# A change to a kernel

A Trainium2 kernel in raw Bass. Each change is traced through the code before it is run; then its result is given, and at the end why.

## The kernel

This version passes the check below. Parts that the changes do not touch are left out, as marked.

~~~python
from contextlib import ExitStack
import concourse.bass as bass
from concourse import mybir
ALU = mybir.AluOpType
AXIS = mybir.AxisListType
ACT = mybir.ActivationFunctionType
F32 = mybir.dt.float32
BF16 = mybir.dt.bfloat16
F16 = mybir.dt.float16
I32 = mybir.dt.int32
P = 128
TABLES = 0
QUAD = 4
LOAD_TILES = 5
# ... lines 15 to 53 stand in the diff
    E, F = edge.shape
    DEG = z_in.shape[0]
    KZ = DEG // P
    FULL = E // P
    REST = E - FULL * P
    NT = FULL + (REST > 0)
    NQ = -(-NT // QUAD)
    NW = N // NODE_P
    SW = SORT_WINDOWS
    LOC = NODE_P
    ROW, SUM, KEY = F + 2, F + 1, F + 1
    NTP = NQ * QUAD
    NLOAD = FULL // LOAD_TILES
    assert N == NW * NODE_P and NODE_P <= P and NW <= P and F == P and NW == SW
# ... lines 68 to 73 stand in the diff
    edges_in = [(quad0[s + 1] - quad0[s]) * QUAD * P if s + 1 < NS else E - quad0[s] * QUAD * P for s in range(NS)]
# ... lines 75 to 86 stand in the diff
        return sum(1 for c in range(min(n, FULL)) if c // LOAD_TILES % EDGE_SLOTS == slot)
    key_chunks = [(0, 0, HEAD), (0, HEAD, NTP // 2), (0, NTP // 2, NT), (1, 0, NTP // 2), (1, NTP // 2, NT)]
    KEYS = len(key_chunks)
    SRC_KEYS = 3
    assert HEAD >= SEGMENT_QUADS[0] * QUAD
    side = [[] for _ in range(NQ)]
    LAG = INDEX_RING + 2
# ... lines 94 to 103 stand in the diff
    def put(q, item):
        side[q].append(item)
# ... lines 106 to 111 stand in the diff
        put(quad0[1] + i - SRC_KEYS, ("keys", i, 0))
    for s in range(1, NS):
        put(quad0[s] - 4, ("starts", s, 0))
        put(quad0[s] - 3, ("lists", s, 0))
    backlog = [0.0, 0.0, 0.0]
    for q in range(2, NQ):
# ... lines 118 to 120 left out
        left = [x for x in todo["totals"] if x[0] == s + 1]
        if left and q >= quad0[s] + 1:
            for _ in range(min(-(-len(left) // max(1, quad0[s + 1] - 5 - q)), len(left))):
# ... lines 124 to 158 stand in the diff
        hot_dh = sb("hot_dh", [P, COUNT_RING, 2, LOC, 2], BF16)
        hot_dl = sb("hot_dl", [P, COUNT_RING, 2, NW, 2], BF16)
        dst_parts = sb("dst_parts", [P, 2, NTP], BF16)
        gate = sb("gate", [P, 2, 2 * D])
        normed = sb("normed", [P, 2, D])
        hot_w = sb("hot_w", [P, HOT_RING, 2, SW, 2], BF16)
        hot_t = sb("hot_t", [P, COUNT_RING, 2, SW, 2], BF16)
        ident = sb("ident", [P, P])
# ... lines 167 to 183 left out
        lists = sb("lists", [P, 5, SW])
        n_int = sb("n_int", [P, 2, SW], I32)
        cols = sb("cols", [P, 2])
        row_f = counts[:, 0:CMAX]
# ... lines 188 to 198 stand in the diff
        w_sb = sb("w_sb", [P, D])
        stats = sb("stats", [P, 2, 6])
        meanvar = sb("meanvar", [P, NW, 2])
# ... lines 202 to 208 stand in the diff
        ps_rank = bank[0][:, 0:SW * QUAD]
        ps_total = bank[1]
        ps_piece = [bank[2], bank[3], bank[5]]
        iota_ps = bank[4][:, 0:LOC]
        ps_in_count = bank[6][0:LOC, 0:NW]
        ps_sumT = bank[0:2]
        ps_y = bank[6:8]
# ... lines 216 to 218 left out
        s_fill_out = sem("s_fill_out")
        s_edge = [sem(f"s_edge{i}") for i in range(EDGE_SLOTS)]
        s_edge_last = sem("s_edge_last")
        s_x = [sem(f"s_x{i}") for i in range(NW // X_WINDOWS)]
# ... lines 223 to 233 stand in the diff
        s_chain = sem("s_chain")
        s_hot_t = sem("s_hot_t")
        s_snap = sem("s_snap")
        s_sumT = sem("s_sumT")
# ... lines 238 to 246 left out
        s_lists = sem("s_lists")
# ... lines 248 to 250 left out
        s_based = sem("s_based")
        s_index = sem("s_index")
# ... lines 253 to 259 stand in the diff
        s_var = sem("s_var")
        s_root = sem("s_root")
# ... lines 262 to 268 stand in the diff
        s_node = sem("s_node")
        s_y = sem("s_y")
        s_added = sem("s_added")
        def by_partition(ap):
            return ap.rearrange("(p w) d -> p w d", w=NW)
        def wait_scattered(eng, n):
            for slot in range(EDGE_SLOTS):
                if scattered(slot, n):
# ... lines 277 to 311 stand in the diff
            sp.dma_start(src_i[:, 0:FULL], src[0:FULL * P].rearrange("(p t) -> p t", p=P)).then_inc(s_src_in, 16)
            def load_edges(g):
                if g >= EDGE_SLOTS:
                    sp.wait_ge(s_scatter[g % EDGE_SLOTS], 16 * LOAD_TILES * (g // EDGE_SLOTS))
                sp.dma_start(edge_ring[:, g % EDGE_SLOTS, :, 0:F],
                             edge[0:FULL * P, :].rearrange("(p t) f -> p t f", p=P)[
                                 :, g * LOAD_TILES:(g + 1) * LOAD_TILES, :]).then_inc(s_edge[g % EDGE_SLOTS], 16)
# ... lines 319 to 323 left out
            sp.dma_start(edge_last[0:REST, 0:F], edge[FULL * P:E, :]).then_inc(s_edge_last, 16)
            for s in range(NS):
                sp.dma_start(area[s][edges_in[s]:edges_in[s] + rows_in[s], :].rearrange("(p k) f -> p (k f)", p=P),
                             fill[:, 0:ROW_GROUPS[s] * ROW]).then_inc(s_fill_out, 16)
            for k, v in enumerate((cent, vor)):
                sp.dma_start(vec_cols[0:NODE_P, k, :], v.rearrange("(p w) o -> p (w o)", w=NW)).then_inc(s_const_in, 16)
            for k, v in enumerate((w_cent, w_vor, b_cent, b_vor, b_sum)):
# ... lines 331 to 363 stand in the diff
            g.iota(pid[:, :], pattern=[[0, 1]], base=0, channel_multiplier=1,
                   allow_small_or_imprecise_dtypes=True).then_inc(s_made, 1)
            g.iota(iota_n[:, :], pattern=[[1, P]], base=0, channel_multiplier=0,
# ... lines 367 to 371 left out
            for q in range(NQ):
                pool.wait_ge(s_index, q + 1)
                for t in tiles(q):
                    c = q * QUAD + t
                    index = pos_i[:, q % INDEX_RING, t:t + 1]
                    rows = area[segment_of(q)][:, :]
                    if c < FULL:
                        load, slot, at = c // LOAD_TILES, c // LOAD_TILES % EDGE_SLOTS, c % LOAD_TILES
                        if at == 0:
                            pool.wait_ge(s_row_key, load + 1)
                        g.indirect_dma_start(rows, bass.IndirectOffsetOnAxis(index, 0), edge_ring[:, slot, at, :],
                                             None).then_inc(s_scatter[slot], 16)
                    else:
# ... lines 385 to 404 stand in the diff
            chained = [0]
            def mark(ins):
                chained[0] += 1
                ins.then_inc(s_chain, 1)
                return chained[0]
            def need(count):
                dve.wait_ge(s_chain, count)
            def link(ins):
                need(mark(ins))
# ... lines 414 to 483 left out
            def make_lists(s):
# ... lines 485 to 494 left out
                link(v.tensor_tensor_scan(ends, ones_f[:, 0:1].to_broadcast([P, SW]), many, 0.0, ALU.mult, ALU.add))
                link(v.tensor_tensor(begins, ends, many, ALU.subtract))
# ... lines 497 to 504 stand in the diff
                v.tensor_scalar(step[0:SW, 0:C], iota_c[0:SW, 0:C], cols[0:SW, 0:1], None, ALU.is_ge).then_inc(s_step, 1)
                dve.wait_ge(s_first_row, s + 1)
# ... lines 507 to 519 stand in the diff
                if c == 0:
                    dve.wait_ge(s_lists, s + 1)
                dve.wait_ge(s_piece_in[n % PIECE_SLOTS], 16 * (n // PIECE_SLOTS + 1))
                if n >= HOT_SLOTS:
                    dve.wait_ge(s_piece, n - HOT_SLOTS + 1)
                G = ROW_GROUPS[s]
                v.scalar_tensor_tensor(out=hot_n[:, n % HOT_SLOTS, 0:G, :],
                                       in0=iota_ps.unsqueeze(1).to_broadcast([P, G, LOC]),
                                       scalar=wkey[:, s % 2, c:c + 1],
                                       in1=piece_ring[:, n % PIECE_SLOTS, 0:G, KEY:ROW].to_broadcast([P, G, LOC]),
                                       op0=ALU.add, op1=ALU.is_equal).then_inc(s_hot_n, 1)
                if c >= FOLD_LAG:
                    fold(s, c - FOLD_LAG)
# ... lines 533 to 552 stand in the diff
                    dve.wait_ge(s_count, h - COUNT_RING + 1)
                hot_tiles(hot_dl[:, b, :, :, :], dst_parts[:, 1, :], h, NW)
                hot_tiles(hot_dh[:, b, :, :, :], dst_parts[:, 0, :], h, LOC).then_inc(s_hot, 1)
            def indegrees():
                dve.wait_ge(s_count, NQ)
                v.tensor_scalar(deg_i[0:LOC, :], ps_in_count, DEG - 1.0, None, ALU.min).then_inc(s_in_deg, 1)
            def stat(w):
                if w % X_WINDOWS == 0:
# ... lines 561 to 576 stand in the diff
                if w >= 2:
# ... lines 578 to 584 stand in the diff
                last.then_inc(s_pre, 1)
# ... lines 586 to 622 stand in the diff
                hot_tiles(hot_w[:, q % HOT_RING, :, :, :], src_w, q, SW).then_inc(s_hot_w, 1)
            def index(q):
                dve.wait_ge(s_pos, q + 1)
                if q >= INDEX_RING:
                    c0 = (q - INDEX_RING) * QUAD
                    for load in sorted({c // LOAD_TILES for c in range(c0, c0 + QUAD)}):
                        dve.wait_ge(s_scatter[load % EDGE_SLOTS], 16 * LOAD_TILES * (load // EDGE_SLOTS + 1))
                v.tensor_copy(pos_i[:, q % INDEX_RING, :], pos_f[:, q % 4, :]).then_inc(s_index, 1)
# ... lines 631 to 637 left out
            for q in range(NQ):
                if q + 1 < NQ:
                    hot_rows(q + 1)
                for what, s, i in side[q] + (after if q == NQ - 1 else []):
# ... lines 642 to 649 left out
                    elif what == "hist":
                        hist(s)
# ... lines 652 to 658 stand in the diff
                        indegrees()
# ... lines 660 to 674 stand in the diff
            act.wait_ge(s_cleared, 1)
            act.dma_start(src_i[0:REST, FULL:NT], src[FULL * P:E].rearrange("(p t) -> p t", t=1)).then_inc(s_src_in, 16)
            act.dma_start(dst_i[0:REST, FULL:NT], dst[FULL * P:E].rearrange("(p t) -> p t", t=1)).then_inc(s_dst_in, 16)
            def positions(q):
# ... lines 679 to 682 left out
                part = ps_rank.rearrange("p (g w t) -> p g w t", g=2, t=2)
                for t in range(QUAD):
                    last = a.activation(junk[:, t, :], part[:, t // 2, :, t % 2], ACT.Relu, bias=mark_col[:, :],
                                        accum_out=pos_f[:, q % 4, t:t + 1])
                last.then_inc(s_pos, 1)
            def row_keys(g):
                act.wait_ge(s_keys, 1 if (g + 1) * LOAD_TILES <= HEAD else SRC_KEYS)
# ... lines 690 to 712 stand in the diff
                positions(q)
                for g in range(2, NLOAD):
                    if max(0, -(-g * LOAD_TILES // QUAD) - 1) == q:
                        row_keys(g)
                if q == NQ - 2:
                    act.wait_ge(s_edge_last, 16)
# ... lines 719 to 750 stand in the diff
            def add_totals(h, hot):
                s = segment_of(h)
                if h == quad0[s] and s > 0:
                    pe.wait_ge(s_lists, s)
# ... lines 755 to 783 left out
            def rebase(q):
# ... lines 785 to 787 left out
                t_.matmul(ps_rank, unmark_b[:, :], hot, start=False, stop=True, skip_group_check=True).then_inc(s_based, 1)
            def piece(s, c):
# ... lines 790 to 817 stand in the diff
                pe.wait_ge(s_hot, h + 1)
                for t in tiles(h):
                    last = t_.matmul(ps_in_count, hot_dh[:, b, t // 2, :, t % 2], hot_dl[:, b, t // 2, :, t % 2],
                                     start=(h == 0 and t == 0), stop=(h == NQ - 1 and t == len(tiles(h)) - 1))
                last.then_inc(s_count, 1)
            for h in range(quad0[1]):
                totals(h)
            for q in range(NQ):
                rank(q)
                for what, s, i in side[q] + (after if q == NQ - 1 else []):
# ... lines 828 to 831 left out
                    elif what == "hist":
                        count(s)
# ... lines 834 to 847 stand in the diff
    import numpy as _np
    import concourse.bacc as _bacc
# ... lines 850 to 866 left out
~~~

## The check

Each version is built for the chip and then run in the instruction-level simulator with its race detector on. The run must end, and the outputs must be finite and agree with the reference within bounds. A version can fail by a data race, a semaphore race, a deadlock, NaN or inf, wrong values, a read of memory that it has not written, or a refusal by the build. The simulator fills memory that was never written with NaN and refuses most reads of bytes that still belong to an earlier tile.

## Change 1, to the kernel above

~~~diff
--- before.py
+++ after.py
@@ -15,39 +15,44 @@
 EDGE_SLOTS = 6
 NODE_P = 125
 WIDE_P = 112
-STORE_WINDOWS = 6
+STORE_WINDOWS = 5
 X_WINDOWS = 5
 HEAD = 100
 EPS = 1e-5
-SEGMENT_QUADS = (25, 175, 130, 86)
+SEGMENT_QUADS = (25, 185, 125, 81)
 ROW_GROUPS = (2, 2, 2, 2)
 SORT_WINDOWS = 100
 PIECE_SLOTS = 11
 HOT_SLOTS = 6
-STAGE = 2
-STAGES = 6
-AHEAD = 10
-TABLE_SLOTS = 6
+PIECE_AHEAD = 3
+ROWS_LOADED = 4
+GROUPS_LOADED = 8
 FOLD_LAG = 2
 PIECE_BANKS = 3
-GATHERS = 6
-Z_GROUP = 10
-INDEX_RING = 12
+GATHERS = 15
+INDEX_RING = 8
 HOT_RING = 3
 COUNT_RING = 3
 LOAD_AHEAD = 4
+ROW_SLOTS = 55
+REST_STORE = 6
+REST_LOAD = 10
 MARK = 2.0 ** 18
-LOAD_LAG = 10
-COUNT_LAG = LOAD_LAG + 4
-SUM_LAG = COUNT_LAG
-PRODUCT_LAG = SUM_LAG + 2
-ADD_LAG = PRODUCT_LAG + 2
-BUDGET = 5.0
+COUNT_LAG = 3
+TURN_LAG = 4
+PRODUCT_LAG = 5
+BIAS_LAG = 5
+ADD_LAG = 7
+Z_LAG = 9
+BACK = 35
+BACK_LAG = 5
+COUNTED = 2
+BUDGET = 5.1
 BACKLOG = 2.0
-BASE = (0.55, 1.2, 2.5)
+BASE = (0.7, 1.4, 2.5)
 COST = {"keys": (8.0, 0.0, 0.0), "totals": (0.36, 0.4, 0.0), "starts": (2.0, 0.0, 0.0), "lists": (8.0, 2.0, 0.0),
-        "hist": (0.8, 0.8, 0.0), "stats": (0.62, 0.0, 0.0), "degrees": (2.0, 0.0, 0.0), "indegrees": (0.3, 0.0, 0.0),
-        "node": (2.3, 0.0, 1.3), "piece2": (0.83, 0.75, 0.3)}
+        "hist": (0.65, 1.1, 0.0), "stats": (0.62, 0.0, 0.0), "degrees": (2.0, 0.0, 0.0), "indegrees": (0.3, 0.0, 0.0),
+        "clear": (3.5, 0.0, 0.0), "node": (2.3, 0.0, 1.3), "piece2": (0.78, 0.75, 0.0)}
 def gnn_kernel(nc, x, src, dst, edge, cent, vor, z_in, z_out, w_cent, b_cent, w_vor, b_vor, w_sum, b_sum,
                tables, out):
     N, D = x.shape
@@ -68,6 +73,15 @@
     assert NT % QUAD == 1 and REST > 0 and FULL % LOAD_TILES == 0 and DEG % P == 0
     assert NW % X_WINDOWS == 0 and DEG <= 2048 and sum(SEGMENT_QUADS) == NQ and SW * QUAD <= 512
     NS = len(SEGMENT_QUADS)
+    CLEARS = 4
+    GUESTS = NW - ROW_SLOTS
+    assert GUESTS <= ROW_SLOTS and GUESTS % X_WINDOWS == 0 and ROW_SLOTS % X_WINDOWS == 0 and X_WINDOWS == STORE_WINDOWS
+    REST_PARTS = GUESTS // X_WINDOWS
+    X_ORDER = list(range(ROW_SLOTS // X_WINDOWS, NW // X_WINDOWS)) + list(range(REST_PARTS, ROW_SLOTS // X_WINDOWS)) + list(
+        range(REST_PARTS))
+    order = [i * X_WINDOWS + w for i in X_ORDER for w in range(X_WINDOWS)]
+    x_quad = [SEGMENT_QUADS[0] + 4 + 2 * i for i in range(NW // X_WINDOWS)]
+    out_quad = [0] * REST_PARTS
     quad0 = [sum(SEGMENT_QUADS[:s]) for s in range(NS + 1)]
     def segment_of(q):
         return max(s for s in range(NS) if quad0[s] <= q)
@@ -75,12 +89,11 @@
     assert max(edges_in) + P < MARK and all(q * QUAD % LOAD_TILES == 0 for q in quad0[:NS])
     rows_in = [P * g for g in ROW_GROUPS]
     GMAX = max(ROW_GROUPS)
-    pieces = [-(-(edges_in[s] // rows_in[s] + SW) // STAGE) * STAGE for s in range(NS)]
+    pieces = [edges_in[s] // rows_in[s] + SW for s in range(NS)]
     piece0 = [sum(pieces[:s]) for s in range(NS + 1)]
     CMAX = max(pieces)
     assert CMAX <= 512
     area = [nc.dram_tensor(f"sorted{s}", (edges_in[s] + rows_in[s], ROW), F32).ap() for s in range(NS)]
-    sums = nc.dram_tensor("sums", (NODE_P, piece0[NS], SUM), F32).ap()
     def tiles(q):
         return range(min(QUAD, NT - q * QUAD))
     def scattered(slot, n):
@@ -94,10 +107,11 @@
     todo = {"totals": [(segment_of(h), ("totals", h, 0)) for h in range(quad0[1], NQ)],
             "piece": [(s, ("piece", s, c)) for s in range(NS - 1) for c in range(pieces[s])],
             "hist": [(0, ("hist", n, 0)) for n in range(NQ)] + [(0, ("indegrees", 0, 0))],
-            "node": [(0, ("degrees", 0, 0))] + [(0, ("node", w, 0)) for w in range(NW + 1)],
-            "stats": [(0, ("stats", w, 0)) for w in range(NW)]}
+            "node": [(0, ("degrees", 0, 0))] + [(0, ("node", j, 0)) for j in range(GUESTS)]
+            + [(0, ("degrees", 1, 0))] + [(0, ("node", j, 0)) for j in range(GUESTS, NW + 1)],
+            "stats": [(0, ("stats", j, 0)) for j in range(NW)]}
     KEYS1 = quad0[1] + KEYS - SRC_KEYS
-    STATS0 = quad0[1] + 50
+    STATS0 = quad0[1] + 40
     backlog = [0.0, 0.0, 0.0]
     def cost(item):
         return COST[f"piece{ROW_GROUPS[item[1]]}" if item[0] == "piece" else item[0]]
@@ -106,6 +120,8 @@
         for e in range(3):
             backlog[e] += cost(item)[e]
     put(0, ("lists", 0, 0))
+    for i in range(CLEARS):
+        put(2 + 2 * i, ("clear", i, 0))
     for i in range(1, SRC_KEYS):
         put(i - 1, ("keys", i, 0))
     for i in range(SRC_KEYS, KEYS):
@@ -124,35 +140,52 @@
                 put(q, todo["totals"].pop(0)[1])
         left = [x for x in todo["piece"] if x[0] < s]
         if q >= quad0[s] + LAG and left:
-            for _ in range(min(-(-len(left) // max(1, quad0[s + 1] - 4 - q)), len(left))):
+            for _ in range(min(-(-len(left) // max(1, quad0[s + 1] - 3 - q)), len(left))):
                 put(q, todo["piece"].pop(0)[1])
-        if q >= STATS0 and todo["stats"]:
-            put(q, todo["stats"].pop(0)[1])
+        for _ in range(2):
+            j = NW - len(todo["stats"])
+            if j < NW and q >= (STATS0 if j < GUESTS else max(x_quad[j // X_WINDOWS], STATS0) + 12):
+                put(q, todo["stats"].pop(0)[1])
         for line in ("node", "hist"):
-            while q >= KEYS1 and todo[line] and not (line == "node" and todo["stats"]):
-                item = todo[line][0][1]
-                kind = item[0]
+            while q >= KEYS1 and todo[line]:
+                kind, b = todo[line][0][1][0:2]
+                if kind == "degrees" and NW - len(todo["stats"]) < (GUESTS, NW)[b]:
+                    break
                 if max(backlog[e] + min(COST[kind][e], BUDGET) for e in range(3)) > BUDGET + BACKLOG:
                     break
                 put(q, todo[line].pop(0)[1])
+                if kind == "node" and b and b % X_WINDOWS == 0 and b <= GUESTS:
+                    out_quad[b // X_WINDOWS - 1] = q + REST_STORE
+                    x_quad[X_ORDER.index(b // X_WINDOWS - 1)] = q + REST_LOAD
                 if kind in ("node", "degrees"):
                     break
     assert not todo["totals"] and not todo["stats"]
     after = [x[1] for kind in ("piece", "hist", "node") for x in todo[kind]]
+    side_ahead = [side[q] for q in range(PIECE_AHEAD, NQ)]
+    side_ahead = [sum(side[0:PIECE_AHEAD + 1], [])] + side_ahead[1:] + [after] + [[] for _ in range(PIECE_AHEAD - 1)]
+    assert len(side_ahead) == NQ
+    ahead = pieces[NS - 1] - SW
+    tail_adds = sorted([(4 + w * (ahead + 10) // ROW_SLOTS if w < ROW_SLOTS else ahead + w - BACK_LAG, "z_in", w)
+                        for w in range(NW)]
+                       + [(ahead + BIAS_LAG + w, "bias", w) for w in range(NW)]
+                       + [(ahead + ADD_LAG + w, "product", w) for w in range(NW)]
+                       + [(ahead + Z_LAG + w, "z_out", w) for w in range(NW)])
+    added = {(kind, w): n + 1 for n, (_, kind, w) in enumerate(tail_adds)}
+    z_order = [(kind, w) for _, kind, w in tail_adds if kind in ("z_in", "z_out")]
     store_start = list(range(0, SW, STORE_WINDOWS)) + [SW]
     with ExitStack() as ctx:
         def sb(name, shape, dt=F32):
             return ctx.enter_context(nc.sbuf_tensor(name, shape, dt))
         def sem(name):
             return ctx.enter_context(nc.semaphore(name))
-        base = sb("base", [P, NW, D])
+        base = sb("base", [P, ROW_SLOTS, D])
+        acc = sb("acc", [P, SW, SUM])
+        assert 6 * NTP <= ROW_SLOTS * D
         work = base[:, :, :].rearrange("p a b -> p (a b)")
         src_i = work[:, 0:NT].bitcast(I32)
         dst_i = work[:, NTP:NTP + NT].bitcast(I32)
         edge_ring = sb("edge_ring", [P, EDGE_SLOTS, LOAD_TILES, ROW])
-        table_ring = edge_ring[:, :, :, :].rearrange("p a b f -> p (a b f)")[:, 0:TABLE_SLOTS * NS * SUM].rearrange(
-            "p (a s n) -> p a s n", s=NS, n=SUM)
-        assert TABLE_SLOTS * NS * SUM <= EDGE_SLOTS * LOAD_TILES * ROW
+        z_rows = edge_ring[:, :, :, :].rearrange("p a b f -> p (a b f)")[:, 0:GATHERS * D].rearrange("p (a n) -> p a n", n=D)
         edge_last = sb("edge_last", [P, ROW])
         key_f = sb("key_f", [P, NTP])
         src_w = sb("src_w", [P, NTP], BF16)
@@ -188,11 +221,8 @@
         step = upto[:, 0:CMAX]
         row_i = sb("row_i", [P, CMAX], I32)
         wkey = sb("wkey", [P, 2, CMAX])
-        same = sb("same", [P, 2, CMAX])
-        last_i = sb("last_i", [P, SW, NS], I32)
         piece_ring = sb("piece_ring", [P, PIECE_SLOTS, GMAX, ROW])
         hot_n = sb("hot_n", [P, HOT_SLOTS, GMAX, LOC])
-        stage = sb("stage", [P, STAGES, STAGE, SUM])
         sumT = sb("sumT", [P, 2, LOC])
         vec_cols = sb("vec_cols", [P, 2, NW])
         rows_b = sb("rows_b", [P, 5, D])
@@ -202,7 +232,6 @@
         rstd = sb("rstd", [P, 3, NW])
         shift = sb("shift", [P, NW])
         deg_i = sb("deg_i", [P, NW], I32)
-        out_count = sb("out_count", [P, NW])
         out_i = sb("out_i", [P, NW], I32)
         fill = piece_ring[:, 0, :, :].rearrange("p k f -> p (k f)")
         bank = [ctx.enter_context(nc.psum_tensor(f"bank{i}", [P, 512], F32)) for i in range(8)]
@@ -223,11 +252,10 @@
         s_scatter = [sem(f"s_scatter{i}") for i in range(EDGE_SLOTS)]
         s_scatter_last = sem("s_scatter_last")
         s_piece_in = [sem(f"s_piece_in{i}") for i in range(PIECE_SLOTS)]
-        s_sum_out = [sem(f"s_sum_out{i}") for i in range(STAGES)]
-        s_table_in = [sem(f"s_table_in{i}") for i in range(TABLE_SLOTS)]
-        s_z_in = [sem(f"s_z_in{i}") for i in range(NW // Z_GROUP)]
-        s_z_out = [sem(f"s_z_out{i}") for i in range(GATHERS)]
-        s_out = sem("s_out")
+        s_z_row = [sem(f"s_z_row{i}") for i in range(GATHERS)]
+        s_out = [sem(f"s_out{i}") for i in range(NW // STORE_WINDOWS)]
+        s_guest_out = [sem(f"s_guest_out{i}") for i in range(REST_PARTS)]
+        s_guest_in = [sem(f"s_guest_in{i}") for i in range(REST_PARTS)]
         s_made = sem("s_made")
         s_cleared = sem("s_cleared")
         s_keys = sem("s_keys")
@@ -253,7 +281,7 @@
         s_row_key = sem("s_row_key")
         s_hot_n = sem("s_hot_n")
         s_piece = sem("s_piece")
-        s_staged = sem("s_staged")
+        s_summed = sem("s_summed")
         s_hot = sem("s_hot")
         s_count = sem("s_count")
         s_mean = sem("s_mean")
@@ -262,7 +290,6 @@
         s_deg = sem("s_deg")
         s_in_deg = sem("s_in_deg")
         s_out_deg = sem("s_out_deg")
-        s_bias = sem("s_bias")
         s_pre = sem("s_pre")
         s_norm = sem("s_norm")
         s_gate = sem("s_gate")
@@ -277,35 +304,29 @@
                     eng.wait_ge(s_scatter[slot], 16 * scattered(slot, n))
             if n > FULL:
                 eng.wait_ge(s_scatter_last, 16)
-        def wait_sums(eng, n):
-            stores = -(-n // STAGE)
-            for b in range(STAGES):
-                if (stores + STAGES - 1 - b) // STAGES:
-                    eng.wait_ge(s_sum_out[b], 16 * ((stores + STAGES - 1 - b) // STAGES))
-        def load_tables(eng, w, segments):
-            if w == 0:
-                wait_scattered(eng, NT)
-            if w >= TABLE_SLOTS:
-                eng.wait_ge(s_sumT, w - TABLE_SLOTS + 1)
-                eng.wait_ge(s_out_deg, w - TABLE_SLOTS + 1)
-            wait_sums(eng, piece0[NS - 1] + edges_in[NS - 1] // rows_in[NS - 1] + w + 1)
-            for s in segments:
-                at = eng.value_load(last_i[0:1, w, s:s + 1], min_val=0, max_val=piece0[NS] - 1)
-                eng.dma_start(table_ring[0:NODE_P, w % TABLE_SLOTS, s, :],
-                              sums[:, bass.ds(at, 1), :].rearrange("p o f -> p (o f)")
-                              ).then_inc(s_table_in[w % TABLE_SLOTS], 16)
-        def load_piece(eng, s, c):
-            n = piece0[s] + c
-            if c == 0 or s == NS - 1 and c == 1:
-                eng.wait_ge(s_fill_out, 16 * NS)
-                wait_scattered(eng, min(quad0[s + 1] * QUAD, NT))
-                eng.wait_ge(s_lists, s + 1)
-            if n >= PIECE_SLOTS:
-                eng.wait_ge(s_piece, n - PIECE_SLOTS + 1)
-            row = eng.value_load(row_i[32 * (s % 2):32 * (s % 2) + 1, c:c + 1], min_val=0, max_val=edges_in[s])
-            eng.dma_start(piece_ring[:, n % PIECE_SLOTS, 0:ROW_GROUPS[s], :].rearrange("p k f -> p (k f)"),
-                         area[s][bass.ds(row, rows_in[s]), :].rearrange("(p k) f -> p (k f)", k=ROW_GROUPS[s])
-                         ).then_inc(s_piece_in[n % PIECE_SLOTS], 16)
+        def loaded(engine, ap, top):
+            return nc.values_load_multi_w_load_instructions(
+                ap, engines=[engine], min_val=0, max_val=top,
+                skip_runtime_bounds_check_because="the lists hold numbers that are clamped to this range when they are made")[1]
+        class Rows:
+            def __init__(self, eng, engine, s):
+                self.eng, self.engine, self.s, self.values = eng, engine, s, []
+            def load(self, c):
+                eng, s = self.eng, self.s
+                n = piece0[s] + c
+                if c == 0:
+                    eng.wait_ge(s_fill_out, 16 * NS)
+                    wait_scattered(eng, min(quad0[s + 1] * QUAD, NT))
+                    eng.wait_ge(s_lists, s + 1)
+                if c % ROWS_LOADED == 0:
+                    self.values = loaded(self.engine, row_i[32 * (s % 2):32 * (s % 2) + 1,
+                                                            c:min(c + ROWS_LOADED, pieces[s])], edges_in[s])
+                if n >= PIECE_SLOTS:
+                    eng.wait_ge(s_piece, n - PIECE_SLOTS + 1)
+                row = self.values[c % ROWS_LOADED]
+                eng.dma_start(piece_ring[:, n % PIECE_SLOTS, 0:ROW_GROUPS[s], :].rearrange("p k f -> p (k f)"),
+                              area[s][bass.ds(row, rows_in[s]), :].rearrange("(p k) f -> p (k f)", k=ROW_GROUPS[s])
+                              ).then_inc(s_piece_in[n % PIECE_SLOTS], 16)
         block = ctx.enter_context(nc.Block())
         @block.sync
         def _(sp):
@@ -331,33 +352,49 @@
                 row = v if k < 2 else v.rearrange("(o d) -> o d", o=1)
                 sp.dma_start(rows_b[:, k, :], row[0].partition_broadcast(P)).then_inc(s_const_in, 16)
             sp.dma_start(w_sb[:, :], w_sum).then_inc(s_const_in, 16)
-            def x_windows(i):
+            def x_windows(j):
+                i = X_ORDER[j]
                 w0, w1 = i * X_WINDOWS, (i + 1) * X_WINDOWS
+                at = w0 % ROW_SLOTS
+                if i < REST_PARTS:
+                    sp.wait_ge(s_guest_out[i], 32)
                 for p0, p1 in ((0, WIDE_P), (WIDE_P, NODE_P)):
-                    sp.dma_start(base[p0:p1, w0:w1, :], by_partition(x)[p0:p1, w0:w1, :]).then_inc(s_x[i], 16)
-            X0 = quad0[1] + 4
+                    sp.dma_start(base[p0:p1, at:at + X_WINDOWS, :], by_partition(x)[p0:p1, w0:w1, :]).then_inc(s_x[j], 16)
+            def guests_out(i):
+                w0 = ROW_SLOTS + i * X_WINDOWS
+                sp.wait_ge(s_node, (i + 1) * X_WINDOWS)
+                for p0, p1 in ((0, WIDE_P), (WIDE_P, NODE_P)):
+                    sp.dma_start(by_partition(out)[p0:p1, w0:w0 + X_WINDOWS, :],
+                                 base[p0:p1, i * X_WINDOWS:(i + 1) * X_WINDOWS, :]).then_inc(s_guest_out[i], 16)
+            def guests_in(i):
+                w0 = ROW_SLOTS + i * X_WINDOWS
+                sp.wait_ge(s_out[i], 32)
+                for p0, p1 in ((0, WIDE_P), (WIDE_P, NODE_P)):
+                    sp.dma_start(base[p0:p1, i * X_WINDOWS:(i + 1) * X_WINDOWS, :],
+                                 by_partition(out)[p0:p1, w0:w0 + X_WINDOWS, :]).then_inc(s_guest_in[i], 16)
+            rows = [Rows(sp, mybir.EngineType.SP, s) for s in range(NS)]
             for q in range(NQ):
                 for g in range(EDGE_SLOTS, NLOAD):
                     if -(-(g - EDGE_SLOTS + 1) * LOAD_TILES // QUAD) + LOAD_AHEAD == q:
                         load_edges(g)
-                if X0 <= q < X0 + 2 * len(s_x) and (q - X0) % 2 == 0:
-                    if q == X0:
-                        sp.wait_ge(s_keys, KEYS)
-                    x_windows((q - X0) // 2)
-                for what, s, i in side[q] + (after if q == NQ - 1 else []):
+                if q == x_quad[0]:
+                    sp.wait_ge(s_keys, KEYS)
+                for j, at in enumerate(x_quad):
+                    if at == q:
+                        x_windows(j)
+                for i, at in enumerate(out_quad):
+                    if at == q:
+                        guests_out(i)
+                for what, s, i in side_ahead[q]:
                     if what == "piece":
-                        load_piece(sp, s, i)
-            ahead = pieces[NS - 1] - SW
-            for c in range(pieces[NS - 1] + LOAD_LAG):
-                if c < pieces[NS - 1] and c % 2 == 0:
-                    load_piece(sp, NS - 1, c)
-                if c >= ahead + LOAD_LAG:
-                    load_tables(sp, c - ahead - LOAD_LAG, range(NS // 2))
-            for w0, w1 in zip(store_start, store_start[1:]):
-                sp.wait_ge(s_added, w1)
-                for p0, p1 in ((0, WIDE_P), (WIDE_P, NODE_P)):
-                    sp.dma_start(by_partition(out)[p0:p1, w0:w1, :], base[p0:p1, w0:w1, :]).then_inc(s_out, 16)
-            sp.wait_ge(s_out, 16 * 2 * (len(store_start) - 1))
+                        rows[s].load(i)
+            for c in range(pieces[NS - 1]):
+                rows[NS - 1].load(c)
+                i, left = divmod(c - ahead - BACK, X_WINDOWS)
+                if left == 0 and 0 <= i < REST_PARTS:
+                    guests_in(i)
+            for stored in s_out:
+                sp.wait_ge(stored, 32)
         @block.gpsimd
         def _(pool):
             g = nc.gpsimd
@@ -385,20 +422,17 @@
                         pool.wait_ge(s_row_key, NLOAD + 1)
                         g.indirect_dma_start(rows, bass.IndirectOffsetOnAxis(index[0:REST, :], 0),
                                              edge_last[0:REST, :], None).then_inc(s_scatter_last, 16)
-            def gather(w, table, index, done):
-                g.indirect_dma_start(base[0:NODE_P, w, :], None, table[:, :],
-                                     bass.IndirectOffsetOnAxis(index[0:NODE_P, w:w + 1], 0),
-                                     compute_op=ALU.add).then_inc(done, 16)
-            pool.wait_ge(s_node, NW)
             pool.wait_ge(s_in_deg, 1)
-            for w in range(NW):
-                gather(w, z_in, deg_i, s_z_in[w // Z_GROUP])
-            for w in range(NW):
-                pool.wait_ge(s_out_deg, w + 1)
-                pool.wait_ge(s_bias, w + 1)
-                if w >= GATHERS:
-                    pool.wait_ge(s_added, w - GATHERS + 1)
-                gather(w, z_out, out_i, s_z_out[w % GATHERS])
+            wait_scattered(pool, NT)
+            for n, (kind, w) in enumerate(z_order):
+                table, index = {"z_in": (z_in, deg_i), "z_out": (z_out, out_i)}[kind]
+                if kind == "z_out":
+                    pool.wait_ge(s_out_deg, w // COUNTED + 1)
+                if n >= GATHERS:
+                    pool.wait_ge(s_added, added[z_order[n - GATHERS]])
+                g.indirect_dma_start(z_rows[0:NODE_P, n % GATHERS, :], None, table[:, :],
+                                     bass.IndirectOffsetOnAxis(index[0:NODE_P, w:w + 1], 0)
+                                     ).then_inc(s_z_row[n % GATHERS], 16)
         @block.vector
         def _(dve):
             v = nc.vector
@@ -497,8 +531,6 @@
                 link(v.scalar_tensor_tensor(out=origin, in0=begins, scalar=-float(rows_in[s]), in1=first,
                                             op0=ALU.mult, op1=ALU.add))
                 v.tensor_copy(change[:, 0:1], origin[:, 0:1])
-                v.tensor_scalar(last_i[:, 0:SW - 1, s], ends[:, 0:SW - 1], piece0[s] - 1.0, None, ALU.add)
-                v.memset(last_i[:, SW - 1:SW, s], piece0[s] + C - 1)
                 v.tensor_tensor(change[:, 1:SW], origin[:, 1:SW], origin[:, 0:SW - 1], ALU.subtract).then_inc(s_list_row, 1)
                 dve.wait_ge(s_list_col, s + 1)
                 link(v.tensor_copy(cols[0:SW, :], ps_total[0:SW, 0:2]))
@@ -507,13 +539,12 @@
                 link(v.scalar_tensor_tensor(out=row_f[:, 0:C], in0=iota_c[:, 0:C], scalar=float(rows_in[s]),
                                             in1=ps_total[:, 0:C], op0=ALU.mult, op1=ALU.add))
                 if s >= 2:
-                    dve.wait_ge(s_staged, piece0[s - 1])
+                    dve.wait_ge(s_summed, piece0[s - 1])
                 at = slice(32 * b, 32 * b + 1)
                 v.tensor_scalar(row_i[at, 0:C], row_f[at, 0:C], float(edges_in[s]), None, ALU.min).then_inc(s_first_taken, 1)
                 dve.wait_ge(s_window_of, s + 1)
-                v.memset(same[:, b, 0:1], 0.0)
-                link(v.tensor_scalar(wkey[:, b, 0:C], ps_total[:, 0:C], -1.0, 256.0, ALU.add, ALU.mult))
-                v.tensor_tensor(same[:, b, 1:C], wkey[:, b, 1:C], wkey[:, b, 0:C - 1], ALU.is_equal).then_inc(s_lists, 1)
+                v.tensor_scalar(row_i[64 + 32 * b:65 + 32 * b, 0:C], ps_total[64 + 32 * b:65 + 32 * b, 0:C], -1.0, None, ALU.add)
+                v.tensor_scalar(wkey[:, b, 0:C], ps_total[:, 0:C], -1.0, 256.0, ALU.add, ALU.mult).then_inc(s_lists, 1)
                 dve.wait_ge(s_lists, s + 1)
             def piece(s, c):
                 n = piece0[s] + c
@@ -533,20 +564,23 @@
                 if c == pieces[s] - 1:
                     for k in range(FOLD_LAG):
                         fold(s, c - FOLD_LAG + 1 + k)
+            groups = []
             def fold(s, c):
                 n = piece0[s] + c
-                b = n // STAGE % STAGES
-                if n % STAGE == 0 and n >= STAGES * STAGE:
-                    dve.wait_ge(s_sum_out[b], 16 * (n // STAGE // STAGES))
+                if c % GROUPS_LOADED == 0:
+                    groups[:] = loaded(mybir.EngineType.DVE, row_i[64 + 32 * (s % 2):65 + 32 * (s % 2),
+                                                                   c:min(c + GROUPS_LOADED, pieces[s])], SW - 1)
                 dve.wait_ge(s_piece, n + 1)
-                to, new = stage[0:LOC, b, n % STAGE, :], ps_piece[n % PIECE_BANKS][0:LOC, 0:SUM]
-                if c == 0:
-                    v.tensor_copy(to, new).then_inc(s_staged, 1)
+                if n == 0:
+                    need(cleared[0])
                 else:
-                    dve.wait_ge(s_staged, n)
-                    v.scalar_tensor_tensor(out=to, in0=stage[0:LOC, (n - 1) // STAGE % STAGES, (n - 1) % STAGE, :],
-                                           scalar=same[0:LOC, s % 2, c:c + 1], in1=new,
-                                           op0=ALU.mult, op1=ALU.add).then_inc(s_staged, 1)
+                    dve.wait_ge(s_summed, n)
+                to = acc[0:LOC, bass.ds(groups[c % GROUPS_LOADED], 1), :].rearrange("p o f -> p (o f)")
+                v.tensor_tensor(to, ps_piece[n % PIECE_BANKS][0:LOC, 0:SUM], to, ALU.add).then_inc(s_summed, 1)
+            cleared = [0]
+            def clear(i):
+                n = SW // CLEARS
+                cleared[0] = mark(v.memset(acc[:, i * n:(i + 1) * n, :], 0.0))
             def hist(h):
                 b = h % COUNT_RING
                 if h >= COUNT_RING:
@@ -561,16 +595,19 @@
                     dve.wait_ge(s_x[w // X_WINDOWS], 32)
                 if w >= 2:
                     dve.wait_ge(s_mean, w - 1)
-                link(v.bn_stats(stats[0:NODE_P, w % 2, :], base[0:NODE_P, w, :]))
+                link(v.bn_stats(stats[0:NODE_P, w % 2, :], base[0:NODE_P, order[w] % ROW_SLOTS, :]))
                 v.bn_aggr(meanvar[0:NODE_P, w, :], stats[0:NODE_P, w % 2, :]).then_inc(s_mean, 1)
-                if w == NW - 1:
-                    dve.wait_ge(s_mean, NW)
-                    v.tensor_scalar(rstd[0:NODE_P, 0, :], meanvar[0:NODE_P, :, 1], EPS, None, ALU.add).then_inc(s_var, 1)
-            def degrees():
-                dve.wait_ge(s_root, 1)
-                link(v.reciprocal(rstd[0:NODE_P, 2, :], rstd[0:NODE_P, 1, :]))
-                v.scalar_tensor_tensor(out=shift[0:NODE_P, :], in0=meanvar[0:NODE_P, :, 0], scalar=-1.0,
-                                       in1=rstd[0:NODE_P, 2, :], op0=ALU.mult, op1=ALU.mult).then_inc(s_deg, 1)
+                if w + 1 in (GUESTS, NW):
+                    w0 = 0 if w < GUESTS else GUESTS
+                    dve.wait_ge(s_mean, w + 1)
+                    v.tensor_scalar(rstd[0:NODE_P, 0, w0:w + 1], meanvar[0:NODE_P, w0:w + 1, 1], EPS, None,
+                                    ALU.add).then_inc(s_var, 1)
+            def degrees(b):
+                ws = slice(*((0, GUESTS), (GUESTS, NW))[b])
+                dve.wait_ge(s_root, b + 1)
+                link(v.reciprocal(rstd[0:NODE_P, 2, ws], rstd[0:NODE_P, 1, ws]))
+                v.scalar_tensor_tensor(out=shift[0:NODE_P, ws], in0=meanvar[0:NODE_P, ws, 0], scalar=-1.0,
+                                       in1=rstd[0:NODE_P, 2, ws], op0=ALU.mult, op1=ALU.mult).then_inc(s_deg, 1)
                 dve.wait_ge(s_const_in, 16 * 8)
             def node_args(w):
                 b = w % 2
@@ -578,7 +615,7 @@
                     dve.wait_ge(s_node, w - 1)
                 for k in range(2):
                     last = v.scalar_tensor_tensor(out=gate[0:NODE_P, b, k * D:(k + 1) * D], in0=rows_b[0:NODE_P, k, :],
-                                                  scalar=vec_cols[0:NODE_P, k, w:w + 1], in1=rows_b[0:NODE_P, 2 + k, :],
+                                                  scalar=vec_cols[0:NODE_P, k, order[w]:order[w] + 1], in1=rows_b[0:NODE_P, 2 + k, :],
                                                   op0=ALU.mult, op1=ALU.add)
                     if k == 0:
                         yield
@@ -586,37 +623,45 @@
                 yield
             def node_sum(w):
                 b = w % 2
-                acc = base[0:NODE_P, w, :]
+                row = base[0:NODE_P, order[w] % ROW_SLOTS, :]
                 dve.wait_ge(s_norm, w + 1)
-                m = mark(v.tensor_tensor(acc, acc, normed[0:NODE_P, b, :], ALU.add))
+                m = mark(v.tensor_tensor(row, row, normed[0:NODE_P, b, :], ALU.add))
                 dve.wait_ge(s_gate, w + 1)
                 yield
                 need(m)
-                m = mark(v.tensor_tensor(acc, acc, gate[0:NODE_P, b, 0:D], ALU.add))
+                m = mark(v.tensor_tensor(row, row, gate[0:NODE_P, b, 0:D], ALU.add))
                 yield
                 need(m)
-                v.tensor_tensor(acc, acc, gate[0:NODE_P, b, D:2 * D], ALU.add).then_inc(s_node, 1)
+                v.tensor_tensor(row, row, gate[0:NODE_P, b, D:2 * D], ALU.add).then_inc(s_node, 1)
                 yield
             def node(w):
                 works = ([node_args(w)] if w < NW else []) + ([node_sum(w - 1)] if w > 0 else [])
                 while works:
                     works = [x for x in works if next(x, "done") != "done"]
-            def count_out(w):
-                dve.wait_ge(s_table_in[w % TABLE_SLOTS], 16 * NS * (w // TABLE_SLOTS + 1))
-                link(v.tensor_reduce(out_count[0:NODE_P, w:w + 1], table_ring[0:NODE_P, w % TABLE_SLOTS, :, F],
-                                     AXIS.X, ALU.add))
-                v.tensor_scalar(out_i[0:NODE_P, w:w + 1], out_count[0:NODE_P, w:w + 1], DEG - 1.0, None,
+            def count_out(i):
+                w0, w1 = i * COUNTED, (i + 1) * COUNTED
+                dve.wait_ge(s_summed, piece0[NS - 1] + ahead + w1)
+                v.tensor_scalar(out_i[0:NODE_P, w0:w1], acc[0:NODE_P, w0:w1, F], DEG - 1.0, None,
                                 ALU.min).then_inc(s_out_deg, 1)
-                if w % Z_GROUP == 0:
-                    dve.wait_ge(s_z_in[w // Z_GROUP], 16 * Z_GROUP)
-                acc = base[0:NODE_P, w, :]
-                v.scalar_tensor_tensor(out=acc, in0=rows_b[0:NODE_P, 4, :], scalar=out_count[0:NODE_P, w:w + 1], in1=acc,
-                                       op0=ALU.mult, op1=ALU.add).then_inc(s_bias, 1)
-            def add_product(w):
-                dve.wait_ge(s_y, w + 1)
-                dve.wait_ge(s_z_out[w % GATHERS], 16 * (w // GATHERS + 1))
-                v.tensor_tensor(base[0:NODE_P, w, :], ps_y[w % 2][0:NODE_P, 0:D], base[0:NODE_P, w, :],
-                                ALU.add).then_inc(s_added, 1)
+            def add_to_row(kind, w):
+                row = base[0:NODE_P, w % ROW_SLOTS, :]
+                if w >= ROW_SLOTS:
+                    dve.wait_ge(s_guest_in[(w - ROW_SLOTS) // X_WINDOWS], 32)
+                before = [added[kind_, w] for kind_ in ("z_in", "bias", "product", "z_out") if added[kind_, w] < added[kind, w]]
+                if before:
+                    dve.wait_ge(s_added, max(before))
+                if kind == "bias":
+                    dve.wait_ge(s_summed, piece0[NS - 1] + ahead + w + 1)
+                    last = v.scalar_tensor_tensor(out=row, in0=rows_b[0:NODE_P, 4, :], scalar=acc[0:NODE_P, w, F:SUM], in1=row,
+                                                  op0=ALU.mult, op1=ALU.add)
+                elif kind == "product":
+                    dve.wait_ge(s_y, w + 1)
+                    last = v.tensor_tensor(row, ps_y[w % 2][0:NODE_P, 0:D], row, ALU.add)
+                else:
+                    n = z_order.index((kind, w))
+                    dve.wait_ge(s_z_row[n % GATHERS], 16 * (n // GATHERS + 1))
+                    last = v.tensor_tensor(row, z_rows[0:NODE_P, n % GATHERS, :], row, ALU.add)
+                last.then_inc(s_added, 1)
             def hot_rows(q):
                 if q >= HOT_RING:
                     dve.wait_ge(s_based, q - HOT_RING + 1)
@@ -652,7 +697,9 @@
                     elif what == "stats":
                         stat(s)
                     elif what == "degrees":
-                        degrees()
+                        degrees(s)
+                    elif what == "clear":
+                        clear(s)
                     elif what == "node":
                         node(s)
                     elif what == "indegrees":
@@ -660,15 +707,16 @@
                     elif what == "piece":
                         piece(s, i)
                 index(q)
-            ahead = pieces[NS - 1] - SW
             dve.wait_ge(s_node, NW)
-            for c in range(pieces[NS - 1] + ADD_LAG):
+            for c in range(pieces[NS - 1] + Z_LAG):
                 if c < pieces[NS - 1]:
                     piece(NS - 1, c)
-                if ahead + COUNT_LAG <= c < pieces[NS - 1] + COUNT_LAG:
-                    count_out(c - ahead - COUNT_LAG)
-                if c >= ahead + ADD_LAG:
-                    add_product(c - ahead - ADD_LAG)
+                i, late = divmod(c - ahead - COUNT_LAG - COUNTED + 1, COUNTED)
+                if late == 0 and 0 <= i < NW // COUNTED:
+                    count_out(i)
+                for at, kind, w in tail_adds:
+                    if at == c:
+                        add_to_row(kind, w)
         @block.scalar
         def _(act):
             a = nc.scalar
@@ -690,23 +738,17 @@
                 act.wait_ge(s_edge[g % EDGE_SLOTS], 16 * (g // EDGE_SLOTS + 1))
                 a.activation(edge_ring[:, g % EDGE_SLOTS, :, KEY], key_f[:, g * LOAD_TILES:(g + 1) * LOAD_TILES],
                              ACT.Copy).then_inc(s_row_key, 1)
-            def store_sums(n):
-                n0 = n - n % STAGE
-                act.wait_ge(s_staged, n0 + STAGE)
-                b = n // STAGE % STAGES
-                act.dma_start(sums[:, n0:n0 + STAGE, :], stage[0:LOC, b, :, :]).then_inc(s_sum_out[b], 16)
-            def piece(s, c):
-                n = piece0[s] + c
-                if n % STAGE == 0 and c >= 2 * STAGE:
-                    store_sums(n - 2 * STAGE)
-                if c == pieces[s] - 1:
-                    store_sums(n - STAGE)
-                    store_sums(n)
             def copy_sum(n):
                 act.wait_ge(s_sumT, n + 1)
                 if n >= 2:
                     act.wait_ge(s_y, n - 1)
                 a.activation(sumT[:, n % 2, :], ps_sumT[n % 2][:, 0:LOC], ACT.Copy).then_inc(s_sumT_sb, 1)
+            def store(i):
+                w0, w1 = store_start[i:i + 2]
+                at = w0 % ROW_SLOTS
+                act.wait_ge(s_added, max(added["z_out", w] for w in range(w0, w1)))
+                for p0, p1 in ((0, WIDE_P), (WIDE_P, NODE_P)):
+                    act.dma_start(by_partition(out)[p0:p1, w0:w1, :], base[p0:p1, at:at + w1 - w0, :]).then_inc(s_out[i], 16)
             row_keys(0)
             row_keys(1)
             for q in range(NQ):
@@ -719,32 +761,27 @@
                     a.activation(edge_last[:, KEY:ROW], key_f[:, FULL:NT], ACT.Copy).then_inc(s_row_key, 1)
                 for what, s, i in side[q] + (after if q == NQ - 1 else []):
                     if what == "degrees":
-                        act.wait_ge(s_var, 1)
-                        a.activation(rstd[0:NODE_P, 1, :], rstd[0:NODE_P, 0, :], ACT.Sqrt).then_inc(s_root, 1)
+                        ws = slice(*((0, GUESTS), (GUESTS, NW))[s])
+                        act.wait_ge(s_var, s + 1)
+                        a.activation(rstd[0:NODE_P, 1, ws], rstd[0:NODE_P, 0, ws], ACT.Sqrt).then_inc(s_root, 1)
                     elif what == "node" and s < NW:
                         b, w = s % 2, s
-                        if s == 0:
-                            act.wait_ge(s_deg, 1)
+                        if s in (0, GUESTS):
+                            act.wait_ge(s_deg, 1 if s == 0 else 2)
                         if s >= 2:
                             act.wait_ge(s_node, s - 1)
-                        a.activation(normed[0:NODE_P, b, :], base[0:NODE_P, w, :], ACT.Relu, bias=shift[0:NODE_P, w:w + 1],
+                        a.activation(normed[0:NODE_P, b, :], base[0:NODE_P, order[w] % ROW_SLOTS, :], ACT.Relu, bias=shift[0:NODE_P, w:w + 1],
                                      scale=rstd[0:NODE_P, 2, w:w + 1]).then_inc(s_norm, 1)
                         act.wait_ge(s_pre, s + 1)
                         a.activation(gate[0:NODE_P, b, :], gate[0:NODE_P, b, :], ACT.Sigmoid).then_inc(s_gate, 1)
-                    elif what == "piece":
-                        piece(s, i)
-            ahead = pieces[NS - 1] - SW
-            for c in range(1, AHEAD, 2):
-                load_piece(act, NS - 1, c)
-            for c in range(pieces[NS - 1] + SUM_LAG + 1):
-                if c + AHEAD < pieces[NS - 1] and (c + AHEAD) % 2 == 1:
-                    load_piece(act, NS - 1, c + AHEAD)
-                if c < pieces[NS - 1]:
-                    piece(NS - 1, c)
-                if ahead + LOAD_LAG <= c < pieces[NS - 1] + LOAD_LAG:
-                    load_tables(act, c - ahead - LOAD_LAG, range(NS // 2, NS))
-                if c >= ahead + SUM_LAG + 1:
-                    copy_sum(c - ahead - SUM_LAG - 1)
+            for w in range(NW):
+                copy_sum(w)
+                stored = w - (Z_LAG - TURN_LAG + 1)
+                if stored in store_start[1:]:
+                    store(store_start.index(stored) - 1)
+            for i in range(len(store_start) - 1):
+                if store_start[i + 1] > NW - 1 - (Z_LAG - TURN_LAG + 1):
+                    store(i)
         @block.tensor
         def _(pe):
             t_ = nc.tensor
@@ -790,28 +827,24 @@
                 n = piece0[s] + c
                 pe.wait_ge(s_hot_n, n + 1)
                 if n >= PIECE_BANKS:
-                    pe.wait_ge(s_staged, n - PIECE_BANKS + 1)
+                    pe.wait_ge(s_summed, n - PIECE_BANKS + 1)
                 to = ps_piece[n % PIECE_BANKS][0:LOC, 0:SUM]
                 for k in range(ROW_GROUPS[s]):
                     last = t_.matmul(to, hot_n[:, n % HOT_SLOTS, k, :], piece_ring[:, n % PIECE_SLOTS, k, 0:SUM], start=(k == 0),
                                      stop=(k == ROW_GROUPS[s] - 1))
                 last.then_inc(s_piece, 1)
-            def add_tables(w):
-                if w == 0:
-                    pe.wait_ge(s_lists, NS)
+            def turn(w):
+                pe.wait_ge(s_summed, piece0[NS - 1] + ahead + w + 1)
                 if w >= 2:
                     pe.wait_ge(s_sumT_sb, w - 1)
-                pe.wait_ge(s_table_in[w % TABLE_SLOTS], 16 * NS * (w // TABLE_SLOTS + 1))
-                for k in range(NS):
-                    last = t_.matmul(ps_sumT[w % 2][:, 0:LOC], table_ring[0:NODE_P, w % TABLE_SLOTS, k, 0:F],
-                                     ident[0:NODE_P, 0:LOC], start=(k == 0), stop=(k == NS - 1))
-                last.then_inc(s_sumT, 1)
+                t_.matmul(ps_sumT[w % 2][:, 0:LOC], acc[0:NODE_P, w, 0:F], ident[0:NODE_P, 0:LOC],
+                          start=True, stop=True).then_inc(s_sumT, 1)
             def product(n):
                 if n == 0:
                     pe.wait_ge(s_in_deg, 1)
                 pe.wait_ge(s_sumT_sb, n + 1)
                 if n >= 2:
-                    pe.wait_ge(s_added, n - 1)
+                    pe.wait_ge(s_added, added["product", n - 2])
                 t_.matmul(ps_y[n % 2][0:NODE_P, 0:D], sumT[:, n % 2, :], w_sb[:, :], start=True, stop=True).then_inc(s_y, 1)
             def count(h):
                 b = h % COUNT_RING
@@ -834,14 +867,13 @@
                     elif what == "piece":
                         piece(s, i)
                 rebase(q)
-            ahead = pieces[NS - 1] - SW
             for c in range(pieces[NS - 1] + PRODUCT_LAG):
                 if c < pieces[NS - 1]:
                     piece(NS - 1, c)
                 if c >= ahead + PRODUCT_LAG:
                     product(c - ahead - PRODUCT_LAG)
-                if ahead + SUM_LAG <= c < pieces[NS - 1] + SUM_LAG:
-                    add_tables(c - ahead - SUM_LAG)
+                if ahead + TURN_LAG <= c < pieces[NS - 1] + TURN_LAG:
+                    turn(c - ahead - TURN_LAG)
 _INS = ['x', 'src', 'dst', 'edge_attr_128', 'node_vec1', 'node_vec1_n2', 'L0_gnn_z_in', 'L0_gnn_z_out',
         'L0_gnn_W_cent', 'L0_gnn_b_cent', 'L0_gnn_W_vor', 'L0_gnn_b_vor', 'L0_gnn_W_sum', 'L0_gnn_b_sum']
 def kernel(**inputs):
~~~

### Trace

1. The diff, hunk by hunk.
 - Constants: STORE_WINDOWS 5, SEGMENT_QUADS (25, 185, 125, 81), GATHERS 15, INDEX_RING 8, ROW_SLOTS 55, lags, costs.
 - Guests: GUESTS, REST_PARTS, X_ORDER, `order`, `x_quad`, `out_quad`.
 - `pieces` without rounding; DRAM `sums` removed.
 - Planner: two `degrees` items, node and stats lists by position, STATS0, `clear` items, stats rate of two per quad, updates of `x_quad`/`out_quad`.
 - `side_ahead`, `tail_adds`, `added`, `z_order`.
 - Buffers: `base` shrinks to ROW_SLOTS, `acc` is new, `z_rows` aliases `edge_ring`; `same`, `last_i`, `stage`, `out_count` go.
 - Semaphores: s_z_row, s_out list, s_guest_out, s_guest_in, s_summed in; s_staged, s_bias, s_sum_out, s_table_in out.
 - SP: `Rows`, `x_windows(j)`, `guests_out`, `guests_in`.
 - Pool: gathers into `z_rows`.
 - Vector: window numbers in `row_i` rows 64/96, `fold` into `acc`, `clear`, `stat`, `degrees(b)`, node slots, `count_out`, `add_to_row`.
 - Scalar: stores, two square roots. Tensor: `turn`, waits on s_summed.

2. Geometry. NW == SW == 100. quad0 = [0, 25, 210, 335, 416], NQ = 416, NT = 415*4+1 = 1661. Load boundaries: 100, 840 and 1340 tiles all divide by 5. Segment 1 has 185*512 = 94720 edges, 370+100 = 470 pieces, within 512. Segments 0 and 2 give 150 and 350. 94720+128 is below 2^18. These asserts close.

3. `side_ahead` length: `side[3:]` has 413 entries, the first is replaced by the sum of side[0..3], then one `after` and two empties: 416. The assert holds.

4. Space. `acc` costs 100*129*4 = 51600 bytes per partition. `base` gives back 45*D*4; `same` (3600), `last_i` (1600), `stage` (6192) and `out_count` (400) go too. D is not printed; GATHERS*D must fit 6*5*130 = 3900, and 6*NTP = 9984 must fit 55*D, so D lies between 182 and 260. The plausible D of 256 gives back 46080, a net decrease. Both bounds hold for it.

5. Guest layout. GUESTS = 45, REST_PARTS = 9. X_ORDER = 11..19, 9, 10, 0..8. Position j: 0..44 are windows 55..99 in slots 0..44; 45..54 are windows 45..54 in their own slots; 55..99 are windows 0..44 in slots 0..44 again. So load position 11 (X_ORDER[11] = 0) reuses slots 0..4 and may come only after guest part 0 has been stored: `if i < REST_PARTS: sp.wait_ge(s_guest_out[i], 32)`. `guests_out(0)` in turn waits `s_node` for 5. As data, this order is sound.

6. Does the planner put the statistics of positions 55 and up behind the nodes that free their slots? `x_quad` begins as 29 + 2i, so x_quad[11] = 51 until node 5 is placed. Stats condition for j >= 45: `q >= max(x_quad[j // X_WINDOWS], STATS0) + 12`, with STATS0 = 25+40 = 65. For j = 45 this is 77; for j = 55, with the initial entry, also 77.
 Running it: from q = 65 two stats go per quad, so j = 2(q-65) and the next. q = 65 puts 0, 1; q = 87 puts 44, 45; q = 92 puts 54, 55. Nothing printed in the stats loop looks at the backlog.

7. Node line over the same quads. `degrees` 0 breaks while fewer than 45 stats are put, so at q = 86 (44 put) it stays, and at q = 87 it goes at the earliest, followed by `break`. Each later quad puts at most one node, because of `if kind in ("node", "degrees"): break`. Node 0 at 88 at the earliest, node 1 at 89, node 5 at 93. The backlog can only delay these. x_quad[11] becomes 103 or more only when node 5 is put, at q >= 93. At q = 92 it is still 51, and the stats of position 55 have been placed in side[92].

8. Could the vector engine still pass that item? `stat(55)`: 55 % 5 == 0, so `dve.wait_ge(s_x[w // X_WINDOWS], 32)` waits on s_x[11]. Its only increments are the two DMAs of `x_windows(11)`. SP issues those at q = x_quad[11] >= 103, after `sp.wait_ge(s_guest_out[0], 32)`. That semaphore is raised by `guests_out(0)`, issued at out_quad[0] >= 99 after `sp.wait_ge(s_node, 5)`. The fifth s_node increment is the end of `node_sum(4)`, which runs inside `node(5)`, in side[93] or later of the same vector stream. The vector engine executes its stream in order (the Trainium skill's PSUM page calls the VectorE queue strict FIFO), and its wait at side[92] stands in front of node(5).
 The cycle is: stat(55) -> x_windows(11) -> guests_out(0) -> node_sum(4) -> behind stat(55). It needs no timing assumption.

9. Could a left-out line move the stats later? The omitted lines in the planner loop precede the totals; the printed stats block stands unconditionally in the loop body. The final value of x_quad is read by SP, not the value at placement, so SP does not load at q = 51. The suspicion does not close.

10. Edge loads tighten it. At SP step q, `load_edges` waits for scatters through about quad q-5, and scatters need s_index of the vector stream, stuck at quad 92. SP would therefore also stop before step 103.

11. Remaining places. `clear`: four memsets of 25 windows at quads 2 to 8, and fold n = 0 waits `need(cleared[0])`, long after; every `acc` row is written first. The s_summed chain orders read-modify-writes on `acc`; `turn(w)` waits for piece ahead+w, the last that can hit window w. PSUM banks 2, 3, 5 are reused after s_summed n-2, which is the fold of piece n-3. Row numbers of segment s sit in partitions 0/32, window numbers in 64/96; reuse for s >= 2 waits for s_summed of all pieces of s-2. `z_rows` over `edge_ring` follows `wait_scattered(pool, NT)`, and each slot's reuse waits for its earlier add. ps_y is freed by added["product", n-2]. None of these fails before the cycle.

12. Weighing. The vector wait at side[92] is met on every schedule, well before any output is stored, and the engines then stand still. The forecast is a deadlock, whether the build or the simulator reports it.

Verdict before the run: it deadlocks (chance of passing: 4 in 100).

### Result

The version deadlocked.

~~~text
DeadlockException: Deadlock detected!
simulate(): machine quiescent with 8 timeline(s) still parked — deadlock:
  Core 0: DVE waits for SP, SP waits for PL, PL waits for DVE.
  Core 0: DVE is stuck at I-20405 (EventSemaphore, just before kernel.py:598): s_x11 (Sem122) is 0 and must be >= 32. SP I-986 (DMACopy, kernel.py:362) would add 16, but comes 64 instructions after I-784, where SP is stuck; 1 more instruction would add to it.
  Core 0: SP is stuck at I-784 (DMACopy, kernel.py:337): s_scatter1 (Sem132) is 1008 and must be >= 1040. PL I-12300 (DMACopy, kernel.py:419) would add 16, but comes 1 instruction after I-12299, where PL is stuck; 216 more instructions would add to it.
  Core 0: PL is stuck at I-12299 (RegisterMove, just before kernel.py:419): s_index (Sem223) is 92 and must be >= 93. DVE I-20421 (TensorCopy, kernel.py:675) would add 1, but comes 9 instructions after I-20405, where DVE is stuck; 323 more instructions would add to it.
  Core 0: ACT is stuck at I-43380 (Activation, kernel.py:776): s_pre (Sem236) is 2 and must be >= 3. DVE I-20414 (TensorScalarPtr, kernel.py:617) would add 1, but comes 5 instructions after I-20405, where DVE is stuck; 97 more instructions would add to it.
  Core 0: PE is stuck at I-49221 (Matmult, kernel.py:793): s_hot_t (Sem206) is 277 and must be >= 278. DVE I-20425 (TensorTensor, kernel.py:498) would add 1, but comes 11 instructions after I-20405, where DVE is stuck; 138 more instructions would add to it.
~~~

## Trying a fix

Steps 6 to 8: DVE's s_x11 wait, 0 of 32, precedes the nodes freeing its slots. Set x_quad of reused slots to NQ until planned. degrees(1) before node(45) closes the same circle for s_x[19]: split at ROW_SLOTS, all 55 resident.

~~~diff
--- before.py
+++ after.py
@@ -81,5 +81,5 @@
         range(REST_PARTS))
     order = [i * X_WINDOWS + w for i in X_ORDER for w in range(X_WINDOWS)]
-    x_quad = [SEGMENT_QUADS[0] + 4 + 2 * i for i in range(NW // X_WINDOWS)]
+    x_quad = [SEGMENT_QUADS[0] + 4 + 2 * i if i < ROW_SLOTS // X_WINDOWS else NQ for i in range(NW // X_WINDOWS)]
     out_quad = [0] * REST_PARTS
     quad0 = [sum(SEGMENT_QUADS[:s]) for s in range(NS + 1)]
@@ -108,6 +108,6 @@
             "piece": [(s, ("piece", s, c)) for s in range(NS - 1) for c in range(pieces[s])],
             "hist": [(0, ("hist", n, 0)) for n in range(NQ)] + [(0, ("indegrees", 0, 0))],
-            "node": [(0, ("degrees", 0, 0))] + [(0, ("node", j, 0)) for j in range(GUESTS)]
-            + [(0, ("degrees", 1, 0))] + [(0, ("node", j, 0)) for j in range(GUESTS, NW + 1)],
+            "node": [(0, ("degrees", 0, 0))] + [(0, ("node", j, 0)) for j in range(ROW_SLOTS)]
+            + [(0, ("degrees", 1, 0))] + [(0, ("node", j, 0)) for j in range(ROW_SLOTS, NW + 1)],
             "stats": [(0, ("stats", j, 0)) for j in range(NW)]}
     KEYS1 = quad0[1] + KEYS - SRC_KEYS
@@ -150,5 +150,5 @@
             while q >= KEYS1 and todo[line]:
                 kind, b = todo[line][0][1][0:2]
-                if kind == "degrees" and NW - len(todo["stats"]) < (GUESTS, NW)[b]:
+                if kind == "degrees" and NW - len(todo["stats"]) < (ROW_SLOTS, NW)[b]:
                     break
                 if max(backlog[e] + min(COST[kind][e], BUDGET) for e in range(3)) > BUDGET + BACKLOG:
@@ -598,11 +598,11 @@
                 link(v.bn_stats(stats[0:NODE_P, w % 2, :], base[0:NODE_P, order[w] % ROW_SLOTS, :]))
                 v.bn_aggr(meanvar[0:NODE_P, w, :], stats[0:NODE_P, w % 2, :]).then_inc(s_mean, 1)
-                if w + 1 in (GUESTS, NW):
-                    w0 = 0 if w < GUESTS else GUESTS
+                if w + 1 in (ROW_SLOTS, NW):
+                    w0 = 0 if w < ROW_SLOTS else ROW_SLOTS
                     dve.wait_ge(s_mean, w + 1)
                     v.tensor_scalar(rstd[0:NODE_P, 0, w0:w + 1], meanvar[0:NODE_P, w0:w + 1, 1], EPS, None,
                                     ALU.add).then_inc(s_var, 1)
             def degrees(b):
-                ws = slice(*((0, GUESTS), (GUESTS, NW))[b])
+                ws = slice(*((0, ROW_SLOTS), (ROW_SLOTS, NW))[b])
                 dve.wait_ge(s_root, b + 1)
                 link(v.reciprocal(rstd[0:NODE_P, 2, ws], rstd[0:NODE_P, 1, ws]))
@@ -762,10 +762,10 @@
                 for what, s, i in side[q] + (after if q == NQ - 1 else []):
                     if what == "degrees":
-                        ws = slice(*((0, GUESTS), (GUESTS, NW))[s])
+                        ws = slice(*((0, ROW_SLOTS), (ROW_SLOTS, NW))[s])
                         act.wait_ge(s_var, s + 1)
                         a.activation(rstd[0:NODE_P, 1, ws], rstd[0:NODE_P, 0, ws], ACT.Sqrt).then_inc(s_root, 1)
                     elif what == "node" and s < NW:
                         b, w = s % 2, s
-                        if s in (0, GUESTS):
+                        if s in (0, ROW_SLOTS):
                             act.wait_ge(s_deg, 1 if s == 0 else 2)
                         if s >= 2:
~~~

Statistics of positions 55 to 99 now follow their planned load by 12 quads, and node(45), which contains node_sum(44), precedes degrees(1). Nodes start near quad 93, so all statistics should be planned by about 165. The risks are a backlog that leaves statistics unplanned and trips the assert, and faults in the untested tail with its guests and gathers. The schedule has ample quads left, so the tail weighs more. Chance of passing: 77 in 100.

The patched version passed the check.

The run confirms the two edits together; neither was tested alone, and nothing was run on a chip. Both orders are cured. The first square root now waits for 55 statistics instead of 45. The forecast's "near quad 93" is only a lower bound. `assert GUESTS <= ROW_SLOTS` should be strict: at equality `node(GUESTS)` falls behind `degrees(1)` again.

## Why change 1 failed

The deciding rule, that a wait holds everything behind it in one engine's stream, is in the message and in the Trainium skill's PSUM page (VectorE is strict FIFO). Before the change `base` had a slot per window, so no load waited for a node.

The second order has its own rule: a batch must not wait for data whose slot is freed by an item behind that batch's start. With `NQ` alone, the last five statistics could never be planned and the build's assert on `todo["stats"]` would fail. A chip would hang on the failing version too; not run.

The trace in hindsight. The forecast was right, and for the real cause. Steps 6 to 8 decided it, and they hold. Step 8's cycle through `guests_out(0)` is real but lies behind the one reported; step 10 supplies that one, SP held on scatters before step 103. Step 7's earliest quads are only bounds: s_pre is 2, so node 2 was still unfinished in quad 92. Step 9 rested partly on left-out planner lines; the stop in quad 92 settles that doubt. The trace did not see the second ordering fault, node item 45 behind the second `degrees`; the patched version removes it by starting the second batch at `ROW_SLOTS`, so that node 45 belongs to the first.

To carry over. When a build-time planner places items using a schedule table that later placements update, check the value each test reads at placement against the final one. Where one engine's stream holds both the item which frees a reused slot and the item that waits for its reload, also check that the first stands ahead of the second.
